# A change to a kernel

A Trainium2 kernel in raw Bass. Each change is traced through the code before it is run; then its result is given, and at the end why.

## The inputs

From the reference program:

~~~python
kernel_name = 'mk_perceiver_d2_seqx_r2_989c77'
~~~

The reference program's inputs, by name, type and shape:

~~~text
x: float32 [1, 512, 512]
ctx_1024: float32 [1, 8192, 512]
L0_xattn_W_Q: float32 [512, 512]
L0_xattn_b_Q: float32 [512]
L0_xattn_W_K: float32 [512, 512]
L0_xattn_b_K: float32 [512]
L0_xattn_W_V: float32 [512, 512]
L0_xattn_b_V: float32 [512]
L0_xattn_W_O: float32 [512, 512]
L0_xattn_b_O: float32 [512]
L0_attn_W_in: float32 [512, 512]
L0_attn_Kx: float32 [256, 1, 3]
L0_attn_Kz: float32 [256, 1, 3]
L0_attn_W_xproj: float32 [48, 256]
L0_attn_W_dt: float32 [256, 32]
L0_attn_b_dt: float32 [256]
L0_attn_A_log: float32 [256, 8]
L0_attn_D: float32 [256]
L0_attn_W_out: float32 [512, 512]
L0_ffn_wg: float32 [512, 8]
L0_ffn_W1: float32 [8, 512, 2048]
L0_ffn_b1: float32 [8, 2048]
L0_ffn_W2: float32 [8, 2048, 512]
L0_ffn_b2: float32 [8, 512]
L1_xattn_in_proj_weight: float32 [1536, 512]
L1_xattn_in_proj_bias: float32 [1536]
L1_xattn_out_w: float32 [512, 512]
L1_xattn_out_b: float32 [512]
L1_attn_Wq: float32 [512, 512]
L1_attn_Wk: float32 [512, 512]
L1_attn_Wv: float32 [512, 512]
L1_attn_Wb: float32 [512, 4]
L1_attn_conv_q: float32 [4, 512]
L1_attn_conv_k: float32 [4, 512]
L1_attn_conv_v: float32 [4, 512]
L1_attn_g_rms: float32 [128]
L1_attn_Wo: float32 [512, 512]
L1_attn_ln_g: float32 [512]
L1_attn_ln_b: float32 [512]
L1_ffn_router_w: float32 [8, 512]
L1_ffn_router_b: float32 [8]
L1_ffn_gate_w: float32 [8, 2048, 512]
L1_ffn_up_w: float32 [8, 2048, 512]
L1_ffn_down_w: float32 [8, 512, 2048]
~~~

## The kernel

This version passes the check below. Parts that the changes do not touch are left out, as marked.

~~~python
from contextlib import ExitStack
import concourse.bass as bass
from concourse import mybir
F32 = mybir.dt.float32
F32R = mybir.dt.float32r
I32 = mybir.dt.int32
U32 = mybir.dt.uint32
ALU = mybir.AluOpType
ACT = mybir.ActivationFunctionType
X = mybir.AxisListType.X
P = 128
TOK, D = 512, 512
TT, KD = TOK // P, D // P
# ... lines 14 to 16 left out
KT = KEYS // P
HEADS, DH = 16, 32
EPS = 1e-5
INNER, DSTATE, DTRANK = 256, 8, 32
DHEADS = 4
CONV = 4
EXPERTS, FF = 8, 2048
CAPACITY = int(TOK / EXPERTS * 1.25) + 1
# ... lines 25 to 31 stand in the diff
        self.sem, self.unit, self.total, self.base = sem, unit, 0, 0
    def up(self):
        self.total += self.unit
        return self.sem, self.unit
    def at(self, n):
        assert n > 0
        return self.sem, self.base + n * self.unit
    def all(self):
        assert self.total > 0
        return self.sem, self.total
class Core:
    def __init__(self, nc, ctx):
        self.nc, self.ctx = nc, ctx
        self.pe, self.act, self.dve, self.pool, self.sp = nc.tensor, nc.scalar, nc.vector, nc.gpsimd, nc.sync
        self.free, self.made = {1: [], 16: []}, 0
        self.psum = ctx.enter_context(nc.psum_tensor("psum", [P, 8, 512], F32))
        self.bank = [self.psum[:, b, :] for b in range(8)]
    def semaphore(self, stage, name, unit=1):
        if not self.free[unit]:
            self.made += 1
            self.free[unit].append(Signal(self.ctx.enter_context(self.nc.semaphore(f"{name}_{self.made}")), unit))
        s = self.free[unit].pop(0)
        s.base = s.total
        stage.callback(self.free[unit].append, s)
        return s
    def signals(self, stage, names):
# ... lines 58 to 63 stand in the diff
        self.nc.all_engine_barrier()
    def sb(self, stack, name, shape, dtype=F32):
        return stack.enter_context(self.nc.sbuf_tensor(name, shape, dtype))
def product(pe, out, lhs, rhs, start, stop):
    pe.matmul(out, lhs[0], rhs[0], start=start, stop=False)
    pe.matmul(out, lhs[0], rhs[1], start=False, stop=False)
    return pe.matmul(out, lhs[1], rhs[0], start=False, stop=stop)
class ProjectContext:
    ORDER = (("k", 0), ("v", 0), ("k", 1), ("v", 1))
    def __init__(self, c, A, S, x, const):
        self.c, self.A, self.S, self.x, self.const = c, A, S, x, const
    def run(self):
        c = self.c
        with ExitStack() as st:
            self.raw = c.sb(st, "w_raw", [P, 2, KD, D])
            self.w = {n: [c.sb(st, f"w{n}_{part}", [P, 2, KD, D], F32R) for part in ("high", "low")] for n in "kv"}
            self.bk = c.sb(st, "bk", [P, 2, KD])
            self.bv = c.sb(st, "bv", [P, 2, D])
# ... lines 82 to 92 stand in the diff
            self.products(c.pe)
# ... lines 94 to 100 stand in the diff
        A, S = self.A, self.S
        def load_chunk(n):
            if n:
                sp.wait_ge(*self.ctx_low.at(n))
            sp.dma_start(self.cx[:], A["ctx"][n * P:(n + 1) * P, :].rearrange("p (k n) -> p k n", k=KD)).then_inc(*self.ctx_in.up())
        load_chunk(0)
        for i, (n, l) in enumerate(self.ORDER):
            if i > 1:
                sp.wait_ge(*self.w_low.at(i - 1))
            sp.dma_start(self.raw[:, i % 2], A["w" + n][l]).then_inc(*self.w_in[i].up())
            if i == 1:
                for layer in range(2):
                    sp.dma_start(self.bk[:, layer], A["bk"][layer]).then_inc(*self.bias_in.up())
# ... lines 114 to 119 stand in the diff
                    load_chunk(n + 1)
                sp.wait_ge(*self.v_added.at((2 * n + l + 1) * 4))
                sp.dma_start(
                    S["v"][l].rearrange("h p t d -> p h (t d)")[:, :, n * (CHUNK // P) * DH:(n + 1) * (CHUNK // P) * DH],
                    self.vrow[:, l].rearrange("p h t d -> p h (t d)")).then_inc(*self.v_out[l].up())
    def products(self, pe):
        w, cparts, bank = self.w, self.cparts, self.c.bank
# ... lines 127 to 146 left out
    def highs_and_key_stores(self, act):
# ... lines 148 to 158 left out
        for n in range(NCHUNK):
            for l in range(2):
                for b in range(KD):
# ... lines 162 to 165 left out
                    act.activation(self.kparts[:, b, 0, :], self.c.bank[b], ACT.Identity, bias=self.bk[:, l, b:b + 1]).then_inc(*self.k_high.up())
                    act.wait_ge(*self.k_high.at(step))
                    act.wait_ge(*self.k_low.at(step))
                    for part in range(2):
                        act.dma_start(self.S["k"][l, part, b * P:(b + 1) * P, n * CHUNK:(n + 1) * CHUNK], self.kparts[:, b, part, :].bitcast(F32)).then_inc(*self.k_out[b].up())
# ... lines 171 to 176 stand in the diff
        dve.wait_ge(*self.bias_in.at(4))
# ... lines 178 to 191 left out
class Normalize:
    def __init__(self, c, st, x, name):
        self.c, self.x = c, x
        self.rows = c.sb(st, name + "_rows", [P, TT, D])
        self.cols = c.sb(st, name + "_cols", [P, KD, TOK])
        self.stats = c.sb(st, name + "_stats", [P, TT, 6])
        self.mv = c.sb(st, name + "_mv", [P, TT, 2])
        self.std = c.sb(st, name + "_std", [P, TT, 2])
        self.stat, self.root, self.row, self.turned, self.col = c.signals(st, f"{name}_stat {name}_root {name}_row {name}_turned {name}_col")
# ... lines 201 to 227 left out
        last = pe.matmul(bank, w[:, k, b * P:(b + 1) * P], xt[:, k, :], start=k == 0, stop=k == KD - 1)
    return last
class CrossAttention:
    KROWS = 3 * DH + 1
    QUADS, PARTS = KT // 4, 4
# ... lines 233 to 236 left out
    FIRST_BANK, OUT_BANK, SUM_BANK = 3, 6, 7
    def __init__(self, c, A, S, x, l):
        self.c, self.A, self.S, self.x, self.l = c, A, S, x, l
# ... lines 240 to 249 left out
    def run(self):
# ... lines 251 to 298 left out
        for at, which in ((0, 0), (1, 1), (2, 0)):
# ... lines 300 to 304 left out
        for at, which in ((0, 0), (1, 0), (2, 1)):
# ... lines 306 to 333 left out
    def loads(self, sp):
# ... lines 335 to 353 left out
    def on_pe(self, pe):
        c, ks, qs, vs, pt, bank = self.c, self.ks, self.qs, self.vs, self.pt, self.c.bank
# ... lines 356 to 398 left out
        def head(h):
            has_next = h + 1 < HEADS
            tiles = list(range(KT)) if has_next else []
# ... lines 402 to 427 left out
            for quad in range(2, self.QUADS):
                by_pool = quad - 1 in self.pool_quads(h)
# ... lines 430 to 483 left out
    def on_dve(self, dve):
        bank = self.c.bank
# ... lines 486 to 518 left out
        for h in range(HEADS):
            done, has_next = 0, h + 1 < HEADS
            for quad in range(self.QUADS):
                upto = KT if quad == self.QUADS - 3 else min(KT, done + self.first_tiles(quad))
# ... lines 523 to 543 left out
    def on_pool(self, pool):
        pt, step = self.pt, 0
        for h in range(HEADS):
            for quad in self.pool_quads(h):
                pool.wait_ge(*self.exp.at(h * KT + 4 * quad + 4))
                tiles = [4 * quad + j for j in range(4)]
# ... lines 550 to 560 left out
class SelectiveScan:
    CB, TAPS, RING = INNER // P, 3, 3
    STEPS = DSTATE * CB
    def __init__(self, c, A, x):
        self.c, self.A, self.x = c, A, x
    def run(self):
# ... lines 567 to 603 left out
    def loads(self, sp):
        sp.dma_start(self.chan[:], self.A["chan"]).then_inc(*self.chan_in.up())
        sp.dma_start(self.w_x[:], self.A["w_xproj"]).then_inc(*self.chan_in.up())
        sp.dma_start(self.w_in[:], self.A["w_in"]).then_inc(*self.w_in_in.up())
        sp.dma_start(self.w_dt[:], self.A["w_dt"]).then_inc(*self.w_dt_in.up())
        sp.dma_start(self.w_out[:], self.A["w_out"]).then_inc(*self.w_out_in.up())
    def on_pe(self, pe):
        c, CB, bank = self.c, self.CB, self.c.bank
# ... lines 612 to 655 left out
    def on_act(self, act):
        c, CB, bank = self.c, self.CB, self.c.bank
        self.norm.on_act(act)
        def silu(b):
# ... lines 660 to 694 left out
        c, CB, bank, chan = self.c, self.CB, self.c.bank, self.chan
# ... lines 696 to 738 left out
    def on_pool(self, pool):
# ... lines 740 to 759 left out
class Router:
    def __init__(self, c, st, l, norm, wr, br):
        n = f"route{l}_"
        self.c, self.norm, self.wr, self.br = c, norm, wr, br
        self.logits = c.sb(st, n + "logits", [P, TT, EXPERTS])
        self.best = c.sb(st, n + "best", [P, TT, 8])
        self.index = c.sb(st, n + "index", [P, TT, 8], U32)
        self.indexf = c.sb(st, n + "indexf", [P, TT, 8])
        self.hot = c.sb(st, n + "hot", [P, TT, 2, EXPERTS])
        self.rank = c.sb(st, f"rank{l}", [P, TT, EXPERTS])
        self.count = c.sb(st, f"count{l}", [P, EXPERTS])
        self.scored, self.logit, self.top, self.indexed, self.hot_made = c.signals(st, f"{n}scored {n}logit {n}top {n}indexed {n}hot")
        self.chosen_made, self.counted, self.rank_made = c.signals(st, f"{n}chosen {n}counted {n}rank")
# ... lines 773 to 785 left out
    def best_on_dve(self, dve):
# ... lines 787 to 797 left out
        for t in range(TT):
            for j in range(2):
                dve.tensor_scalar(self.hot[:, t, j, :], self.c.iota[:, 0:EXPERTS], self.indexf[:, t, j:j + 1], None, ALU.is_equal).then_inc(*self.hot_made.up())
        dve.wait_ge(*self.hot_made.at(2 * TT))
    def ranks_on_dve(self, dve):
        dve.wait_ge(*self.counted.at(1))
        dve.tensor_copy(self.count[:], self.c.bank[6][:, 0:EXPERTS]).then_inc(*self.rank_made.up())
# ... lines 805 to 818 stand in the diff
            n = f"moe{l}_"
            self.wr = c.sb(st, f"wr{l}", [P, KD, EXPERTS])
            self.br = c.sb(st, f"br{l}", [P, TT, EXPERTS])
# ... lines 822 to 827 stand in the diff
                self.tile_of = c.sb(st, "tile_of", [P, 4, EXPERTS])
                self.owner = c.sb(st, "owner", [1, TILES1, EXPERTS])
                self.ownerf = c.sb(st, "ownerf", [1, TILES1])
# ... lines 831 to 858 stand in the diff
                self.plan_on_pe(c.pe, self.router.hot[:, :, 0, :])
                self.plan_top1_on_act(c.act)
            else:
                c.sp.dma_start(self.wr[:], self.A["moe1_router"]).then_inc(*self.router_in.up())
                for t in range(TT):
                    c.sp.dma_start(self.br[:, t, :], self.A["moe1_router_b"].partition_broadcast(P)).then_inc(*self.router_in.up())
# ... lines 865 to 875 stand in the diff
        self.norm.on_pe(pe)
        self.router.scores_on_pe(pe)
        pe.wait_ge(*(self.router.chosen_made.at(1) if self.two else self.router.hot_made.at(2 * TT)))
# ... lines 879 to 883 left out
    def plan_top2_on_act(self, act):
        self.norm.on_act(act)
        act.wait_ge(*self.plan.at(1))
        act.activation(self.small[:, 0, :], self.small[:, 0, :], ACT.Exp).then_inc(*self.exped.up())
    def plan_top1_on_dve(self, dve):
        router, prod, hot, plan = self.router, self.prod, self.router.hot[:, :, 0, :], self.plan
        dve.memset(self.br[:], 0.0).then_inc(*self.zeroed.up())
        self.norm.on_dve(dve)
        dve.wait_ge(*self.zeroed.at(1))
        router.best_on_dve(dve)
        router.ranks_on_dve(dve)
        for t in range(TT):
            dve.tensor_scalar(prod[:, t, :], router.logits[:, t, :], router.best[:, t, 0:1], None, ALU.subtract).then_inc(*plan.up())
        total, weight, r, e, valid, slot = (self.small[:, k, :] for k in range(6))
# ... lines 898 to 905 left out
        dve.tensor_tensor(prod[:], hot, self.c.iota[:, None, 0:EXPERTS].to_broadcast([P, TT, EXPERTS]), ALU.mult).then_inc(*plan.up())
        dve.wait_ge(*plan.at(TT + 5))
        dve.tensor_reduce(e, prod[:], X, ALU.add).then_inc(*plan.up())
        dve.tensor_scalar(valid, r, float(CAPACITY), None, ALU.is_le).then_inc(*plan.up())
# ... lines 910 to 920 stand in the diff
        self.norm.on_dve(dve)
        router.best_on_dve(dve)
        dve.tensor_tensor(self.chosen[:], router.hot[:, :, 0, :], router.hot[:, :, 1, :], ALU.add).then_inc(*router.chosen_made.up())
        router.ranks_on_dve(dve)
        d, w1, w2, slot1, slot2 = (self.small[:, k, :] for k in range(5))
# ... lines 926 to 932 left out
        need, end, start, _ = (self.tile_of[:, k, :] for k in range(4))
# ... lines 934 to 953 left out
        dve.tensor_tensor(self.owner[:], end[0:1, None, :].to_broadcast([1, TILES1, EXPERTS]),
                          c.iota[0:1, 0:TILES1, None].to_broadcast([1, TILES1, EXPERTS]), ALU.is_le).then_inc(*plan.up())
        dve.wait_ge(*plan.at(13 + TT))
        dve.tensor_reduce(self.ownerf[:], self.owner[:], X, ALU.add).then_inc(*plan.up())
        dve.wait_ge(*plan.at(14 + TT))
# ... lines 959 to 974 stand in the diff
                g = j * self.pieces + w
# ... lines 976 to 997 stand in the diff
            for i in range(JB):
# ... lines 999 to 1064 stand in the diff
            act.wait_ge(*self.raw_in[g % self.RAW].at(g // self.RAW + 1))
# ... lines 1066 to 1210 stand in the diff
    return bank.rearrange("p (h n) -> p h n", h=DHEADS)
def flat(a):
    return a.rearrange("p h n -> p (h n)")
class DeltaRule:
    STEPS = (LEVELS - 1) * TT
    def __init__(self, c, A, x):
        self.c, self.A, self.x = c, A, x
    def run(self):
# ... lines 1219 to 1273 left out
    def loads(self, sp):
        for to, n, landed in zip(self.w, "qkvo", self.w_in):
            sp.dma_start(to[:], self.A["d_w" + n]).then_inc(*landed.up())
        sp.dma_start(self.taps[:], self.A["d_taps"]).then_inc(*self.small_in.up())
        sp.dma_start(self.wb[:], self.A["d_wb"]).then_inc(*self.small_in.up())
        sp.dma_start(self.g_rms[:], self.A["d_rms"]).then_inc(*self.small_in.up())
        sp.dma_start(self.ln[:, 0, :], self.A["d_lng"].partition_broadcast(P)).then_inc(*self.small_in.up())
        sp.dma_start(self.ln[:, 1, :], self.A["d_lnb"].partition_broadcast(P)).then_inc(*self.small_in.up())
# ... lines 1282 to 1289 left out
    def features_on_pe(self, pe):
        bank, cols = self.c.bank, self.norm.cols
# ... lines 1292 to 1316 left out
    def features_on_act(self, act):
        bank = self.c.bank
        def silu(n):
# ... lines 1320 to 1336 left out
        bank, taps = self.c.bank, self.taps
# ... lines 1338 to 1375 left out
        c, bank = self.c, self.c.bank
# ... lines 1377 to 1433 left out
        bank = self.c.bank
# ... lines 1435 to 1445 left out
        c, bank = self.c, self.c.bank
# ... lines 1447 to 1491 left out
        bank = self.c.bank
# ... lines 1493 to 1515 left out
        bank = self.c.bank
# ... lines 1517 to 1526 left out
        bank = self.c.bank
# ... lines 1528 to 1549 left out
    def output_on_pe(self, pe):
        bank, cols = self.c.bank, self.norm.cols
# ... lines 1552 to 1599 left out
def perceiver(nc, A, out):
    with ExitStack() as ctx:
        c = Core(nc, ctx)
# ... lines 1603 to 1629 stand in the diff
    i, j = np.arange(P)[:, None], np.arange(P)[None, :]
    level = [(i // (2 << n) == j // (2 << n)) & ((i >> n) % 2 == 1) & ((j >> n) % 2 == 0) for n in range(LEVELS)]
    parts = {
# ... lines 1633 to 1638 stand in the diff
def arrange(np, x, ctx_1024, **w):
    def rows(a, k=None):
# ... lines 1641 to 1650 left out
    A = {
# ... lines 1652 to 1696 left out
~~~

## The check

Each version is built for the chip and then run in the instruction-level simulator with its race detector on. The run must end, and the outputs must be finite and agree with the reference within bounds. A version can fail by a data race, a semaphore race, a deadlock, NaN or inf, wrong values, a read of memory that it has not written, or a refusal by the build. The simulator fills memory that was never written with NaN and refuses most reads of bytes that still belong to an earlier tile.

## Change 1, to the kernel above

~~~diff
--- before.py
+++ after.py
@@ -25,7 +25,7 @@
 FT = FF // P
 FB = FF // 512
 LEVELS = 7
-BY_POOL_0, BY_POOL_1 = (5,), (8, 10)
+BY_POOL_0, BY_POOL_1 = (1, 4, 7), (1, 4, 7, 10)
 TILES1 = (2 * TOK + EXPERTS * (P - 1)) // P
 class Signal:
     def __init__(self, sem, unit):
@@ -58,6 +58,8 @@
         return [self.semaphore(stage, n) for n in names.split()]
     def landings(self, stage, names):
         return [self.semaphore(stage, n, 16) for n in names.split()]
+    def pool_landings(self, names):
+        return [Signal(self.ctx.enter_context(self.nc.semaphore(f"{n}_{self.made}_pool")), 16) for n in names.split()]
     def barrier(self):
         for engine in (self.pe, self.act, self.dve, self.pool, self.sp):
             engine.drain()
@@ -82,11 +84,14 @@
             self.cx = c.sb(st, "cx", [P, KD, CHUNK])
             self.cparts = c.sb(st, "cparts", [P, 2, 2, KD, CHUNK], F32R)
             self.kparts = c.sb(st, "kparts", [P, 4, 2, CHUNK], F32R)
+            self.nothing = c.sb(st, "nothing", [P, D])
             self.vrow = c.sb(st, "vrow", [P, 2, HEADS, CHUNK // P, DH])
             self.w_high, self.w_low, self.ctx_high, self.ctx_low = c.signals(st, "w_high w_low ctx_high ctx_low")
             self.k_made, self.v_made, self.k_high, self.k_low, self.v_added = c.signals(st, "k_made v_made k_high k_low v_added")
             self.w_in = c.landings(st, "w_in_0 w_in_1 w_in_2 w_in_3")
             self.ctx_in, self.bias_in, self.x_in = c.landings(st, "ctx_in bias_in x_in")
+            self.zeroed, = c.signals(st, "zeroed")
+            self.zeros_out, = c.landings(st, "zeros_out")
             self.k_out = c.landings(st, "k_out_0 k_out_1 k_out_2 k_out_3")
             self.v_out = c.landings(st, "v_out_0 v_out_1")
             self.loads_and_stores(c.sp)
@@ -94,7 +99,7 @@
             self.highs_and_key_stores(c.act)
             self.lows_and_values(c.dve)
             self.context_lows(c.pool)
-            for s in (self.x_in, *self.k_out, *self.v_out):
+            for s in (self.x_in, self.zeros_out, *self.k_out, *self.v_out):
                 c.sp.wait_ge(*s.all())
             c.barrier()
     def loads_and_stores(self, sp):
@@ -114,6 +119,11 @@
                     sp.dma_start(self.bv[:, layer], A["bv"][layer].partition_broadcast(P)).then_inc(*self.bias_in.up())
         sp.dma_start(self.const[:], A["constants"]).then_inc(*self.x_in.up())
         sp.dma_start(self.x[:], A["x"].rearrange("(t p) d -> p t d", p=P)).then_inc(*self.x_in.up())
+        sp.wait_ge(*self.zeroed.at(1))
+        for t in range(TILES1):
+            sp.dma_start(S["x_slots"][t * P:(t + 1) * P, :], self.nothing[:]).then_inc(*self.zeros_out.up())
+        for t in range(TT):
+            sp.dma_start(S["y_slots"][(EXPERTS + t) * P:(EXPERTS + t + 1) * P, :], self.nothing[:]).then_inc(*self.zeros_out.up())
         for n in range(NCHUNK):
             for l in range(2):
                 if l == 1 and n + 1 < NCHUNK:
@@ -171,6 +181,7 @@
             if n + 1 < NCHUNK:
                 split_chunk(n + 1)
     def lows_and_values(self, dve):
+        dve.memset(self.nothing[:], 0.0).then_inc(*self.zeroed.up())
         for i, (n, l) in enumerate(self.ORDER):
             dve.wait_ge(*self.w_high.at(i + 1))
             dve.tensor_tensor(self.w[n][1][:, l], self.raw[:, i % 2], self.w[n][0][:, l].bitcast(F32), ALU.subtract).then_inc(*self.w_low.up())
@@ -805,14 +816,15 @@
         dve.tensor_copy(self.rank[:], self.c.bank[5][:, 0:TT * EXPERTS].rearrange("p (t e) -> p t e", t=TT)).then_inc(*self.rank_made.up())
         dve.wait_ge(*self.rank_made.at(2))
 class Experts:
-    AHEAD, OUT_BANK, JB = 3, 2, FT // FB
-    def __init__(self, c, A, x, l):
-        self.c, self.A, self.x, self.l = c, A, x, l
+    AHEAD, RAW, CUT, JB = 3, 6, 4, FT // FB
+    TURN_BANK, X_BANK, OUT_BANK = 4, 6, 7
+    def __init__(self, c, A, S, x, l):
+        self.c, self.A, self.S, self.x, self.l = c, A, S, x, l
         self.two = l == 1
         self.tiles = TILES1 if self.two else EXPERTS
         self.pieces = (3 if self.two else 2) * FB
-        self.RAW, self.CUT = (6, 4) if self.two else (4, 4)
         self.by_pool = BY_POOL_1 if self.two else BY_POOL_0
+        self.choices = 2 if self.two else 1
     def run(self):
         c, l = self.c, self.l
         with ExitStack() as st:
@@ -822,6 +834,7 @@
             self.small = c.sb(st, f"small{l}", [P, 6, TT])
             self.prod = c.sb(st, f"prod{l}", [P, TT, EXPERTS])
             self.chosen = c.sb(st, f"chosen{l}", [P, TT, EXPERTS])
+            self.row_of = c.sb(st, f"row_of{l}", [P, self.choices, TT], U32)
             self.norm = Normalize(c, st, self.x, f"ln_m{l}")
             self.router = Router(c, st, l, self.norm, self.wr, self.br)
             if self.two:
@@ -831,28 +844,27 @@
                 self.owneri = c.sb(st, "owneri", [1, TILES1], I32)
             self.raw = c.sb(st, n + "raw", [P, self.RAW, KD, 512])
             self.cut = c.sb(st, n + "cut", [P, self.CUT, 2, KD, 512], F32R)
-            self.xparts = c.sb(st, n + "xparts", [P, 2, TT, D], F32R)
-            self.sel = c.sb(st, n + "sel", [P, TT, P], F32R)
-            self.selw = c.sb(st, n + "selw", [P, TT, P])
-            self.sel2 = c.sb(st, n + "sel2", [P, TT, P])
-            self.selwt = c.sb(st, n + "selwt", [P, TOK])
-            self.slots = c.sb(st, n + "slots", [P, P])
-            self.xg = c.sb(st, n + "xg", [P, 2, KD, P], F32R)
+            self.xrow = c.sb(st, n + "xrow", [P, 2, D])
+            self.xg = c.sb(st, n + "xg", [P, 2, 2, KD, P], F32R)
             self.h = c.sb(st, n + "h", [P, FF])
             self.ht = c.sb(st, n + "ht", [P, 2, FT, P], F32R)
-            self.yrow = c.sb(st, n + "yrow", [P, D])
+            self.yrow = c.sb(st, n + "yrow", [P, 2, D])
             if not self.two:
-                self.bias1 = c.sb(st, n + "bias1", [P, FT])
-                self.bias2 = c.sb(st, n + "bias2", [P, D])
+                self.bias1 = c.sb(st, n + "bias1", [P, EXPERTS, FT])
+                self.bias2 = c.sb(st, n + "bias2", [P, 2, D])
                 self.act_out = c.sb(st, n + "act_out", [P, 2, self.JB, P])
-                self.bias_in, = c.landings(st, "expert_bias_in")
+                self.bias1_in, = c.landings(st, "bias1_in")
+                self.bias2_in = c.landings(st, "bias2_in_0 bias2_in_1")
             self.router_in, = c.landings(st, "router_in")
+            self.x_sent, *self.y_back = c.pool_landings("x_sent y_back_0 y_back_1 y_back_2 y_back_3")
             self.raw_in = c.landings(st, " ".join(f"raw_in_{r}" for r in range(self.RAW)))
-            self.zeroed, self.plan, self.exped, self.slot_made = c.signals(st, "zeroed plan exped slot_made")
-            self.xn_high, self.xn_low, self.high, self.low_dve, self.low_pool = c.signals(st, "xn_high xn_low piece_high piece_low_dve piece_low_pool")
-            self.slots_set, self.hot, self.gathered, self.xg_copied = c.signals(st, "slots_set slot_hot gathered xg_copied")
+            self.xrow_in = c.landings(st, "xrow_in_0 xrow_in_1")
+            self.y_out = c.landings(st, "y_out_0 y_out_1")
+            self.zeroed, self.plan, self.exped, self.slot_made, self.rows_known = c.signals(st, "zeroed plan exped slot_made rows_known")
+            self.high, self.low_dve, self.low_pool = c.signals(st, "piece_high piece_low_dve piece_low_pool")
+            self.x_turned, self.xg_high, self.xg_low = c.signals(st, "x_turned xg_high xg_low")
             self.used, self.silu, self.h_done, self.h_turned, self.gelu, self.ht_high, self.ht_low = c.signals(st, "piece_used silu_done h_done h_turned gelu_done ht_high ht_low")
-            self.y_done, self.w_turned, self.w_copied, self.scattered, self.x_added = c.signals(st, "y_done weights_turned weights_copied scattered x_added")
+            self.y_done, self.x_added = c.signals(st, "y_done x_added")
             if not self.two:
                 c.sp.dma_start(self.wr[:], self.A["moe0_router"]).then_inc(*self.router_in.up())
                 self.plan_top1_on_dve(c.dve)
@@ -865,11 +877,11 @@
                 self.plan_top2_on_dve(c.dve)
                 self.plan_on_pe(c.pe, self.chosen)
                 self.plan_top2_on_act(c.act)
-            self.loads(c.sp)
+            self.loads_and_stores(c.sp)
+            self.on_pool(c.pool)
             self.on_pe(c.pe)
             self.on_act(c.act)
             self.on_dve(c.dve)
-            self.on_pool(c.pool)
             c.barrier()
     def plan_on_pe(self, pe, chosen):
         pe.wait_ge(*self.router_in.all())
@@ -910,11 +922,14 @@
         dve.wait_ge(*plan.at(TT + 7))
         dve.scalar_tensor_tensor(slot, e, float(P), r, ALU.mult, ALU.add).then_inc(*plan.up())
         dve.wait_ge(*plan.at(TT + 8))
+        dve.scalar_tensor_tensor(slot, slot, -1.0, self.c.spare[:], ALU.add, ALU.subtract).then_inc(*plan.up())
+        dve.wait_ge(*plan.at(TT + 9))
         dve.tensor_tensor(slot, slot, valid, ALU.mult).then_inc(*plan.up())
-        dve.wait_ge(*plan.at(TT + 9))
-        dve.tensor_scalar(slot, slot, -1.0, None, ALU.add).then_inc(*plan.up())
         dve.wait_ge(*plan.at(TT + 10))
-        self.pos, self.gate = [slot], [weight]
+        dve.tensor_tensor(slot, slot, self.c.spare[:], ALU.add).then_inc(*plan.up())
+        dve.wait_ge(*plan.at(TT + 11))
+        dve.tensor_copy(self.row_of[:, 0, :], slot).then_inc(*self.rows_known.up())
+        self.gate = [weight]
     def plan_top2_on_dve(self, dve):
         c, router, prod, plan = self.c, self.router, self.prod, self.plan
         dve.wait_ge(*self.router_in.all())
@@ -959,16 +974,22 @@
         dve.tensor_scalar(self.ownerf[:], self.ownerf[:], float(EXPERTS - 1), None, ALU.min).then_inc(*plan.up())
         dve.wait_ge(*plan.at(15 + TT))
         dve.tensor_copy(self.owneri[:], self.ownerf[:]).then_inc(*self.slot_made.up())
-        dve.wait_ge(*self.slot_made.at(1))
-        self.pos, self.gate = [slot1, slot2], [w1, w2]
+        dve.tensor_copy(self.row_of[:, 0, :], slot1).then_inc(*self.rows_known.up())
+        dve.tensor_copy(self.row_of[:, 1, :], slot2).then_inc(*self.rows_known.up())
+        self.gate = [w1, w2]
     def low_done(self, g):
         by_pool = g % self.pieces in self.by_pool
         nth = sum((v % self.pieces in self.by_pool) == by_pool for v in range(g + 1))
         return (self.low_pool if by_pool else self.low_dve).at(nth)
-    def loads(self, sp):
-        n = f"moe{self.l}_w"
+    def loads_and_stores(self, sp):
+        n, xs, ys = f"moe{self.l}_w", self.S["x_slots"], self.S["y_slots"]
+        def store(j):
+            sp.wait_ge(*self.y_done.at(j + 1))
+            sp.dma_start(ys[j * P:(j + 1) * P, :], self.yrow[:, j % 2, :]).then_inc(*self.y_out[j % 2].up())
         if self.two:
             sp.wait_ge(*self.slot_made.at(1))
+        else:
+            sp.dma_start(self.bias1[:], self.A["moe0_b1"].rearrange("(e p) f -> p e f", p=P)).then_inc(*self.bias1_in.up())
         for j in range(self.tiles):
             expert = sp.value_load(self.owneri[0:1, j:j + 1], min_val=0, max_val=EXPERTS - 1) if self.two else j
             for w in range(self.pieces):
@@ -976,22 +997,50 @@
                 if g >= self.RAW:
                     sp.wait_ge(*self.low_done(g - self.RAW))
                 sp.dma_start(self.raw[:, g % self.RAW], self.A[n][bass.ds((expert * self.pieces + w) * P, P), :].rearrange("p (k n) -> p k n", k=KD)).then_inc(*self.raw_in[g % self.RAW].up())
+                if w == (5 if j == 0 else 0):
+                    if j == 0:
+                        sp.wait_ge(*self.x_sent.at(TT * self.choices))
+                    if j > 1:
+                        sp.wait_ge(*self.x_turned.at(j - 1))
+                    sp.dma_start(self.xrow[:, j % 2, :], xs[j * P:(j + 1) * P, :]).then_inc(*self.xrow_in[j % 2].up())
+                    if not self.two:
+                        if j > 1:
+                            sp.wait_ge(*self.y_done.at(j - 1))
+                        sp.dma_start(self.bias2[:, j % 2, :], self.A["moe0_b2"][j * P:(j + 1) * P, :]).then_inc(*self.bias2_in[j % 2].up())
+                if j and w == self.pieces - 3:
+                    store(j - 1)
+        store(self.tiles - 1)
+    def on_pool(self, pool):
+        pool.wait_ge(*self.norm.row.at(TT))
+        pool.wait_ge(*self.rows_known.at(self.choices))
+        for n in range(self.choices):
+            for t in range(TT):
+                pool.indirect_dma_start(self.S["x_slots"], bass.IndirectOffsetOnAxis(ap=self.row_of[:, n, t:t + 1], axis=0), self.norm.rows[:, t, :], None).then_inc(*self.x_sent.up())
+        for g in range(self.tiles * self.pieces):
+            if g % self.pieces in self.by_pool:
+                pool.wait_ge(*self.high.at(g + 1))
+                pool.tensor_tensor(self.cut[:, g % self.CUT, 1], self.raw[:, g % self.RAW], self.cut[:, g % self.CUT, 0].bitcast(F32), ALU.subtract).then_inc(*self.low_pool.up())
+        for s in self.y_out:
+            pool.wait_ge(*s.all())
+        pool.wait_ge(*self.x_turned.at(self.tiles))
+        for t in range(TT):
+            for n in range(self.choices):
+                pool.indirect_dma_start(self.back(t, n), None, self.S["y_slots"][0:(TILES1 if self.two else EXPERTS + TT) * P, :], bass.IndirectOffsetOnAxis(ap=self.row_of[:, n, t:t + 1], axis=0)).then_inc(*self.y_back[t].up())
+    def back(self, t, n):
+        return (self.norm.rows[:, t, :], self.norm.cols[:, t, :])[n]
     def on_pe(self, pe):
-        c, bank, xg, ht, cut, JB = self.c, self.c.bank, self.xg, self.ht, self.cut, self.JB
-        def gather(j):
-            pe.wait_ge(*self.hot.at((j + 1) * TT * (5 if self.two else 2)))
+        c, bank, ht, cut, JB = self.c, self.c.bank, self.ht, self.cut, self.JB
+        def turn_x(j):
+            pe.wait_ge(*self.xrow_in[j % 2].at(j // 2 + 1))
             if j:
-                pe.wait_ge(*self.x_added.at(TT * j - 1))
-                pe.wait_ge(*self.w_copied.at(j))
-            for part in range(2):
-                for k in range(KD):
-                    for t in range(TT):
-                        last = pe.matmul(bank[6 + part][:, k * P:(k + 1) * P], self.xparts[:, part, t, k * P:(k + 1) * P], self.sel[:, t, :], start=t == 0, stop=t == TT - 1)
-            last.then_inc(*self.gathered.up())
-        def into_hidden(g, to):
+                pe.wait_ge(*self.xg_low.at(j))
+            for k in range(KD):
+                last = pe.transpose(bank[self.X_BANK][:, k * P:(k + 1) * P], self.xrow[:, j % 2, k * P:(k + 1) * P], c.ident[:])
+            last.then_inc(*self.x_turned.up())
+        def into_hidden(j, g, to):
             pe.wait_ge(*self.low_done(g))
             for k in range(KD):
-                last = product(pe, to, [xg[:, part, k, :] for part in range(2)], [cut[:, g % self.CUT, part, k, :] for part in range(2)], k == 0, k == KD - 1)
+                last = product(pe, to, [self.xg[:, j % 2, part, k, :] for part in range(2)], [cut[:, g % self.CUT, part, k, :] for part in range(2)], k == 0, k == KD - 1)
             last.then_inc(*self.used.up())
         def out_of_hidden(g, db):
             pe.wait_ge(*self.low_done(g))
@@ -999,66 +1048,43 @@
                 f = db * JB + i
                 last = product(pe, bank[self.OUT_BANK], [ht[:, part, f, :] for part in range(2)], [cut[:, g % self.CUT, part, i, :] for part in range(2)], f == 0, f == FT - 1)
             last.then_inc(*self.used.up())
-        def scatter(j, t):
-            pe.matmul(bank[6 + t % 2], self.selwt[:, t * P:(t + 1) * P], self.yrow[:], start=True, stop=True).then_inc(*self.scattered.up())
         def turn_hidden(j, fb):
             pe.wait_ge(*self.h_done.at(FB * j + fb + 1))
             if fb >= 2:
                 pe.wait_ge(*self.ht_low.at(FB * j + fb - 1))
             for i in range(JB):
-                last = pe.transpose(bank[4 + fb % 2][:, i * P:(i + 1) * P], self.h[:, (fb * JB + i) * P:(fb * JB + i + 1) * P], c.ident[:])
+                last = pe.transpose(bank[self.TURN_BANK + fb % 2][:, i * P:(i + 1) * P], self.h[:, (fb * JB + i) * P:(fb * JB + i + 1) * P], c.ident[:])
             last.then_inc(*self.h_turned.up())
-        def turn_weights(j):
-            pe.wait_ge(*self.x_added.at(TT * (j + 1)))
-            for t in range(TT):
-                last = pe.transpose(bank[7][:, t * P:(t + 1) * P], self.selw[:, t, :], c.ident[:])
-            last.then_inc(*self.w_turned.up())
         def tile(j):
             g, per = j * self.pieces, self.pieces // FB - 1
-            pe.wait_ge(*self.xg_copied.at(2 * (j + 1)))
+            pe.wait_ge(*self.xg_low.at(j + 1))
             for fb in range(FB):
-                if fb >= 2:
-                    pe.wait_ge(*self.h_done.at(FB * j + fb - 1))
-                into_hidden(g + per * fb, bank[2 * (fb % 2)])
-                if fb == 2:
-                    turn_weights(j)
                 if self.two:
-                    into_hidden(g + per * fb + 1, bank[2 * (fb % 2) + 1])
-                if fb == 0:
-                    if j:
-                        pe.wait_ge(*self.y_done.at(j))
-                    else:
-                        pe.wait_ge(*self.zeroed.at(2 if self.two else 3))
-                    scatter(j - 1, 0)
-                    scatter(j - 1, 1)
+                    if fb >= 2:
+                        pe.wait_ge(*self.h_done.at(FB * j + fb - 1))
+                    into_hidden(j, g + 2 * fb, bank[2 * (fb % 2)])
+                    into_hidden(j, g + 2 * fb + 1, bank[2 * (fb % 2) + 1])
                 else:
+                    into_hidden(j, g + fb, bank[fb])
+                if fb:
                     turn_hidden(j, fb - 1)
-                if fb == 1:
-                    for t in range(2, TT):
-                        pe.wait_ge(*self.x_added.at(TT * j + t - 1))
-                        scatter(j - 1, t)
             if j + 1 < self.tiles:
-                gather(j + 1)
-            pe.wait_ge(*self.h_done.at(FB * (j + 1)))
+                turn_x(j + 1)
+            if j:
+                pe.wait_ge(*self.y_done.at(j))
             for db in range(FB):
-                pe.wait_ge(*self.ht_low.at(FB * j + db + 1))
+                if db + 1 < FB:
+                    pe.wait_ge(*self.ht_low.at(FB * j + db + 1))
+                else:
+                    pe.wait_ge(*self.ht_low.at(FB * (j + 1)))
                 out_of_hidden(g + self.pieces - FB + db, db)
                 if db == 0:
                     turn_hidden(j, FB - 1)
-        pe.wait_ge(*self.xn_low.at(1))
-        gather(0)
+        turn_x(0)
         for j in range(self.tiles):
             tile(j)
-        pe.wait_ge(*self.y_done.at(self.tiles))
-        pe.wait_ge(*self.w_copied.at(self.tiles))
-        for t in range(TT):
-            if t >= 2:
-                pe.wait_ge(*self.x_added.at(TT * self.tiles + t - 1))
-            scatter(self.tiles - 1, t)
     def on_act(self, act):
         bank, JB, last_piece = self.c.bank, self.JB, self.tiles * self.pieces
-        act.wait_ge(*self.norm.row.at(TT))
-        act.copy(self.xparts[:, 0], self.norm.rows[:]).then_inc(*self.xn_high.up())
         def high(g):
             if g >= last_piece:
                 return
@@ -1066,145 +1092,102 @@
             if g >= self.CUT:
                 act.wait_ge(*self.used.at(g - self.CUT + 1))
             act.copy(self.cut[:, g % self.CUT, 0], self.raw[:, g % self.RAW]).then_inc(*self.high.up())
-        def copy_gathered(j):
-            act.wait_ge(*self.gathered.at(j + 1))
-            for part in range(2):
-                act.copy(self.xg[:, part], bank[6 + part].rearrange("p (k n) -> p k n", k=KD)).then_inc(*self.xg_copied.up())
+        def x_high(j):
+            act.wait_ge(*self.x_turned.at(j + 1))
+            act.copy(self.xg[:, j % 2, 0], bank[self.X_BANK].rearrange("p (k n) -> p k n", k=KD)).then_inc(*self.xg_high.up())
         def leave_hidden(j, fb):
-            b, part = bank[2 * (fb % 2)], self.h[:, fb * 512:(fb + 1) * 512]
             if self.two:
                 act.wait_ge(*self.used.at(j * self.pieces + 2 * fb + 1))
-                act.activation(part, b, ACT.Silu).then_inc(*self.silu.up())
-            else:
-                act.wait_ge(*self.used.at(j * self.pieces + fb + 1))
-                act.copy(part, b).then_inc(*self.h_done.up())
-        def load_biases(j):
-            if j:
-                act.wait_ge(*self.y_done.at(j))
-            act.dma_start(self.bias1[:], self.A["moe0_b1"][j * P:(j + 1) * P, :]).then_inc(*self.bias_in.up())
-            act.dma_start(self.bias2[:], self.A["moe0_b2"][j * P:(j + 1) * P, :]).then_inc(*self.bias_in.up())
+                act.activation(self.h[:, fb * 512:(fb + 1) * 512], bank[2 * (fb % 2)], ACT.Silu).then_inc(*self.silu.up())
         def leave_turned(j, fb):
-            b, to = bank[4 + fb % 2], self.ht[:, 0, fb * JB:(fb + 1) * JB, :]
+            b = bank[self.TURN_BANK + fb % 2]
             act.wait_ge(*self.h_turned.at(FB * j + fb + 1))
             if self.two:
-                act.copy(to, b.rearrange("p (j n) -> p j n", j=JB)).then_inc(*self.ht_high.up())
+                act.copy(self.ht[:, 0, fb * JB:(fb + 1) * JB, :], b.rearrange("p (j n) -> p j n", j=JB)).then_inc(*self.ht_high.up())
                 return
-            if fb == 0:
-                act.wait_ge(*self.bias_in.at(2 * (j + 1)))
+            if FB * j + fb >= 2:
+                act.wait_ge(*self.ht_low.at(FB * j + fb - 1))
             for i in range(JB):
-                act.activation(self.act_out[:, fb % 2, i, :], b[:, i * P:(i + 1) * P], ACT.Gelu, bias=self.bias1[:, fb * JB + i:fb * JB + i + 1]).then_inc(*self.gelu.up())
-            act.wait_ge(*self.gelu.at((FB * j + fb + 1) * JB))
-            act.copy(to, self.act_out[:, fb % 2]).then_inc(*self.ht_high.up())
-        def copy_weights(j):
-            act.wait_ge(*self.w_turned.at(j + 1))
-            act.copy(self.selwt[:], bank[7]).then_inc(*self.w_copied.up())
+                act.activation(self.act_out[:, fb % 2, i, :], b[:, i * P:(i + 1) * P], ACT.Gelu, bias=self.bias1[:, j, fb * JB + i:fb * JB + i + 1]).then_inc(*self.gelu.up())
+        if not self.two:
+            act.wait_ge(*self.bias1_in.at(1))
         for g in range(self.AHEAD):
             high(g)
-        copy_gathered(0)
+        x_high(0)
         for j in range(self.tiles):
             g, per = j * self.pieces + self.AHEAD, self.pieces // FB - 1
             for fb in range(FB):
-                high(g + per * fb)
-                if fb == 2 and self.two:
-                    copy_weights(j)
-                if self.two:
-                    high(g + per * fb + 1)
+                for i in range(per):
+                    high(g + per * fb + i)
                 leave_hidden(j, fb)
-                if fb == 2 and not self.two:
-                    copy_weights(j)
-                if fb == 0 and not self.two:
-                    load_biases(j)
                 if fb:
                     leave_turned(j, fb - 1)
             if j + 1 < self.tiles:
-                copy_gathered(j + 1)
+                x_high(j + 1)
             for db in range(FB):
                 high(g + self.pieces - FB + db)
                 if db == 0:
                     leave_turned(j, FB - 1)
     def on_dve(self, dve):
-        bank, JB, slots, last_piece = self.c.bank, self.JB, self.slots, self.tiles * self.pieces
-        dve.wait_ge(*self.xn_high.at(1))
-        dve.tensor_tensor(self.xparts[:, 1], self.norm.rows[:], self.xparts[:, 0].bitcast(F32), ALU.subtract).then_inc(*self.xn_low.up())
-        dve.tensor_copy(slots[:], self.c.iota[:]).then_inc(*self.slots_set.up())
-        dve.memset(self.selwt[:], 0.0).then_inc(*self.zeroed.up())
-        dve.memset(self.yrow[:], 0.0).then_inc(*self.zeroed.up())
-        dve.wait_ge(*self.slots_set.at(1))
+        bank, JB, last_piece = self.c.bank, self.JB, self.tiles * self.pieces
         def low(g):
             if g >= last_piece or g % self.pieces in self.by_pool:
                 return
             dve.wait_ge(*self.high.at(g + 1))
             dve.tensor_tensor(self.cut[:, g % self.CUT, 1], self.raw[:, g % self.RAW], self.cut[:, g % self.CUT, 0].bitcast(F32), ALU.subtract).then_inc(*self.low_dve.up())
-        def select(j, t):
-            pos, gate, made = self.pos, self.gate, (j * TT + t) * (5 if self.two else 2)
-            dve.tensor_scalar(self.sel[:, t, :], slots[:], pos[0][:, t:t + 1], None, ALU.is_equal).then_inc(*self.hot.up())
-            dve.tensor_scalar(self.selw[:, t, :], slots[:], pos[0][:, t:t + 1], gate[0][:, t:t + 1], ALU.is_equal, ALU.mult).then_inc(*self.hot.up())
-            if self.two:
-                dve.tensor_scalar(self.sel2[:, t, :], slots[:], pos[1][:, t:t + 1], gate[1][:, t:t + 1], ALU.is_equal, ALU.mult).then_inc(*self.hot.up())
-                dve.wait_ge(*self.hot.at(made + 1))
-                dve.scalar_tensor_tensor(self.sel[:, t, :], slots[:], pos[1][:, t:t + 1], self.sel[:, t, :].bitcast(F32), ALU.is_equal, ALU.add).then_inc(*self.hot.up())
-                dve.wait_ge(*self.hot.at(made + 3))
-                dve.tensor_tensor(self.selw[:, t, :], self.selw[:, t, :], self.sel2[:, t, :], ALU.add).then_inc(*self.hot.up())
-        def next_tile(j):
-            dve.wait_ge(*self.w_turned.at(j))
-            dve.wait_ge(*self.hot.at(j * TT * (5 if self.two else 2)))
-            dve.tensor_scalar(slots[:], slots[:], float(P), None, ALU.add).then_inc(*self.slots_set.up())
-            dve.wait_ge(*self.slots_set.at(j + 1))
-            for t in range(TT):
-                select(j, t)
+        def x_low(j):
+            dve.wait_ge(*self.xg_high.at(j + 1))
+            dve.tensor_tensor(self.xg[:, j % 2, 1], bank[self.X_BANK].rearrange("p (k n) -> p k n", k=KD), self.xg[:, j % 2, 0].bitcast(F32), ALU.subtract).then_inc(*self.xg_low.up())
         def leave_hidden(j, fb):
             part = self.h[:, fb * 512:(fb + 1) * 512]
-            dve.wait_ge(*self.silu.at(FB * j + fb + 1))
-            dve.wait_ge(*self.used.at(j * self.pieces + 2 * fb + 2))
-            dve.tensor_tensor(part, part, bank[2 * (fb % 2) + 1], ALU.mult).then_inc(*self.h_done.up())
+            if self.two:
+                dve.wait_ge(*self.silu.at(FB * j + fb + 1))
+                dve.wait_ge(*self.used.at(j * self.pieces + 2 * fb + 2))
+                dve.tensor_tensor(part, part, bank[2 * (fb % 2) + 1], ALU.mult).then_inc(*self.h_done.up())
+            else:
+                dve.wait_ge(*self.used.at(j * self.pieces + fb + 1))
+                dve.tensor_copy(part, bank[fb]).then_inc(*self.h_done.up())
         def leave_turned(j, fb):
             high, to = self.ht[:, 0, fb * JB:(fb + 1) * JB, :], self.ht[:, 1, fb * JB:(fb + 1) * JB, :]
-            source = bank[4 + fb % 2].rearrange("p (j n) -> p j n", j=JB) if self.two else self.act_out[:, fb % 2]
+            if self.two:
+                source = bank[self.TURN_BANK + fb % 2].rearrange("p (j n) -> p j n", j=JB)
+            else:
+                source = self.act_out[:, fb % 2]
+                dve.wait_ge(*self.gelu.at((FB * j + fb + 1) * JB))
+                dve.tensor_copy(high, source).then_inc(*self.ht_high.up())
             dve.wait_ge(*self.ht_high.at(FB * j + fb + 1))
             dve.tensor_tensor(to, source, high.bitcast(F32), ALU.subtract).then_inc(*self.ht_low.up())
-        def add_to_x(j, t):
-            dve.wait_ge(*self.scattered.at(TT * j + t + 1))
-            dve.tensor_tensor(self.x[:, t, :], bank[6 + t % 2], self.x[:, t, :], ALU.add).then_inc(*self.x_added.up())
-        for t in range(TT):
-            select(0, t)
         for g in range(self.AHEAD):
             low(g)
+        x_low(0)
         for j in range(self.tiles):
             g, per = j * self.pieces + self.AHEAD, self.pieces // FB - 1
             for fb in range(FB):
-                low(g + per * fb)
-                if fb == 2 and self.two and j + 1 < self.tiles:
-                    next_tile(j + 1)
-                if self.two:
-                    low(g + per * fb + 1)
-                    leave_hidden(j, fb)
-                if fb == 2 and not self.two and j + 1 < self.tiles:
-                    next_tile(j + 1)
-                if fb == 0:
-                    add_to_x(j, 0)
-                    add_to_x(j, 1)
-                else:
+                for i in range(per):
+                    low(g + per * fb + i)
+                leave_hidden(j, fb)
+                if fb:
                     leave_turned(j, fb - 1)
-                if fb == 1:
-                    add_to_x(j, 2)
-                    add_to_x(j, 3)
+            if j + 1 < self.tiles:
+                x_low(j + 1)
             for db in range(FB):
                 low(g + self.pieces - FB + db)
                 if db == 0:
                     leave_turned(j, FB - 1)
+            if j > 1:
+                dve.wait_ge(*self.y_out[j % 2].at(j // 2))
             dve.wait_ge(*self.used.at((j + 1) * self.pieces))
             if self.two:
-                dve.tensor_copy(self.yrow[:], bank[self.OUT_BANK]).then_inc(*self.y_done.up())
+                dve.tensor_copy(self.yrow[:, j % 2, :], bank[self.OUT_BANK]).then_inc(*self.y_done.up())
             else:
-                dve.wait_ge(*self.bias_in.at(2 * (j + 1)))
-                dve.tensor_tensor(self.yrow[:], bank[self.OUT_BANK], self.bias2[:], ALU.add).then_inc(*self.y_done.up())
-        for t in range(TT):
-            add_to_x(self.tiles, t)
-    def on_pool(self, pool):
-        for g in range(self.tiles * self.pieces):
-            if g % self.pieces in self.by_pool:
-                pool.wait_ge(*self.high.at(g + 1))
-                pool.tensor_tensor(self.cut[:, g % self.CUT, 1], self.raw[:, g % self.RAW], self.cut[:, g % self.CUT, 0].bitcast(F32), ALU.subtract).then_inc(*self.low_pool.up())
+                dve.wait_ge(*self.bias2_in[j % 2].at(j // 2 + 1))
+                dve.tensor_tensor(self.yrow[:, j % 2, :], bank[self.OUT_BANK], self.bias2[:, j % 2, :], ALU.add).then_inc(*self.y_done.up())
+        for t in range(TT):
+            dve.wait_ge(*self.y_back[t].at(self.choices))
+            for n in range(self.choices):
+                if n:
+                    dve.wait_ge(*self.x_added.at(t * self.choices + n))
+                dve.scalar_tensor_tensor(self.x[:, t, :], self.back(t, n), self.gate[n][:, t:t + 1], self.x[:, t, :], ALU.mult, ALU.add).then_inc(*self.x_added.up())
 def over_heads(mask):
     return mask[:, None, :].to_broadcast([P, DHEADS, P])
 def heads_of(bank):
@@ -1603,27 +1586,29 @@
         scratch = {
             "k": nc.dram_tensor("k_parts", [2, 2, D, KEYS], F32, kind="Internal").ap(),
             "v": nc.dram_tensor("v_heads", [2, HEADS, P, KT, DH], F32, kind="Internal").ap(),
+            "x_slots": nc.dram_tensor("x_slots", [TILES1 * P, D], F32, kind="Internal").ap(),
+            "y_slots": nc.dram_tensor("y_slots", [TILES1 * P, D], F32, kind="Internal").ap(),
             "q": nc.dram_tensor("q_parts", [2, 2, D, TOK], F32, kind="Internal").ap(),
         }
         x = c.sb(ctx, "x_rows", [P, TT, D])
         const = c.sb(ctx, "constants", [P, CONST_COLS])
-        c.ident, c.ones, c.iota, c.upto, c.lower, c.level0, c.fold, c.pick = (
-            const[:, CONST_AT[n][0]:CONST_AT[n][1]] for n in ("ident", "ones", "iota", "upto", "lower", "level0", "fold", "pick"))
+        c.ident, c.ones, c.iota, c.upto, c.lower, c.level0, c.fold, c.pick, c.spare = (
+            const[:, CONST_AT[n][0]:CONST_AT[n][1]] for n in ("ident", "ones", "iota", "upto", "lower", "level0", "fold", "pick", "spare"))
         c.level_t = [const[:, CONST_AT["level_t"][0] + k * P:CONST_AT["level_t"][0] + (k + 1) * P] for k in range(LEVELS)]
         ProjectContext(c, A, scratch, x, const).run()
         CrossAttention(c, A, scratch, x, 0).run()
         SelectiveScan(c, A, x).run()
-        Experts(c, A, x, 0).run()
+        Experts(c, A, scratch, x, 0).run()
         CrossAttention(c, A, scratch, x, 1).run()
         DeltaRule(c, A, x).run()
-        Experts(c, A, x, 1).run()
+        Experts(c, A, scratch, x, 1).run()
         with ExitStack() as st:
             stored, = c.landings(st, "stored")
             nc.sync.dma_start(out.rearrange("(t p) d -> p t d", p=P), x[:]).then_inc(*stored.up())
             nc.sync.wait_ge(*stored.all())
 CONST_AT, CONST_COLS = {}, 0
 for _name, _cols in (("ident", P), ("ones", P), ("iota", P), ("upto", P), ("lower", P), ("level0", P),
-                     ("level_t", LEVELS * P), ("fold", DH), ("pick", DSTATE * P)):
+                     ("level_t", LEVELS * P), ("fold", DH), ("pick", DSTATE * P), ("spare", TT)):
     CONST_AT[_name] = (CONST_COLS, CONST_COLS + _cols)
     CONST_COLS += _cols
 def constants(np):
@@ -1633,6 +1618,7 @@
         "ident": i == j, "ones": i + j >= 0, "iota": j + 0 * i, "upto": i <= j, "lower": i > j, "level0": level[0],
         "level_t": np.concatenate([m.T for m in level], 1),
         "fold": i % DH == j[:, :DH],
+        "spare": (EXPERTS + j[:, :TT]) * P + i,
         "pick": np.concatenate([(i == s) & (j >= 0) for s in range(DSTATE)], 1),
     }
     return np.concatenate([parts[n].astype(np.float32) for n in CONST_AT], 1)
~~~

### Trace

1. Hunks in order.
- `BY_POOL_0/1` become (1,4,7) and (1,4,7,10).
- `pool_landings` makes fresh unit-16 semaphores.
- `ProjectContext` adds `nothing`, `zeroed`, `zeros_out` and 19 zero stores into `x_slots` and `y_slots`.
- `Experts` takes `S`. RAW is 6 and CUT 4; banks are TURN 4/5, X 6, OUT 7. `sel*`, `xparts` and `slots` go; `row_of`, double `xrow`, `xg`, `yrow`, `bias2` and a whole `bias1` come.
- The plans produce `row_of`. SP loads `xrow` and stores `yrow`. Pool scatters first and gathers last.
- PE turns rows, ACT/DVE split them, and DVE adds gated results to `x`.
- Two DRAM tensors and the constant `spare` are added.

2. Constants: FB=4, FT=16, JB=4, TILES1=2040//128=15. Pieces are 8 (moe0) and 12 (moe1). `spare` is `(EXPERTS + j[:, :TT]) * P + i`, shape [128,4], values 1024..1535. `CONST_AT` has it last with TT columns; `parts` is joined in `CONST_AT` order, so its place in the dict is harmless. It lands with `x_in`, which SP waits for before the barrier.

3. Is the top-1 row right, and is each in-place step ordered? `slot = e*128 + r` is increment TT+8. After `plan.at(TT + 8)` comes `(slot + -1) - spare` (TT+9), then times `valid` (TT+10), then plus `spare` (TT+11), each behind its wait. A kept token gets e*128+r-1, the old `pos`. A dropped one gets its own row 1024..1535. CAPACITY is 81, so a tile never overflows. All numbers are small integers, exact in fp32, and the copy to U32 is exact.

4. Top-2: `tensor_copy(self.row_of[:, 0, :], slot1)` lost the `slot_made.at(1)` wait in front. The DVE has already waited `plan.at(15 + TT)`, so every plan increment up to that count precedes the copy. The lines making `slot1` are left out; the old `select` compared it with `iota` from 0, so it is zero-based.

5. Are all DRAM bytes written before a read? The 15 zero stores cover `x_slots` rows 0..1919. The four cover `y_slots` rows 1024..1535. The memset of `nothing` precedes through `sp.wait_ge(*self.zeroed.at(1))`, and `zeros_out` is waited in full. moe0 stores y tiles 0..7 (rows 0..1023), and its gather slice is `(EXPERTS + TT) * P` = 1536 rows: all written. moe1 stores 15 tiles and slices 1920. Unfilled `x_slots` rows in moe1 keep moe0's finite rows; no token gathers their results. A dropped token gathers zero, so its contribution is zero.

6. Scatter: Pool waits `norm.row.at(TT)` and `rows_known.at(choices)`, then issues 4 or 8 indirect DMAs. The Trainium skill, in "DMA: Bandwidth & Descriptors", demands unique indices within one scatter. Rows are unique within and across DMAs, since a tile slot belongs to one token and the two choices differ. SP waits for `x_sent.at(TT * self.choices)`, the full total, so no partial count is trusted. The DMAs write disjoint rows; a detector judging whole access patterns rather than rows would see an overlap, a residual doubt.

7. Gather destinations `norm.rows` and `norm.cols`: who may still read them? The scatter read `rows`. SP waited for all `x_sent` before `xrow`, later stored y, and Pool waits `y_out` on both parities. `s.all()` is full because `loads_and_stores` is built before `on_pool`. PE's router reads of `cols` precede its turns, and Pool waits `x_turned.at(self.tiles)`; the skill gives matmul completion in program order. Shapes: `cols[:, t, :]` is [128,512], as is `rows[:, t, :]`.

8. Gather semaphores: `y_back[t]` takes one or two DMAs, and the wait is for 16 or 32, the total. In moe1, t=1, n=1 waits `x_added.at(3)`, the increment of t=1, n=0. That closes the in-place `x` chain. Gates are old values on the same engine, and the DVE has already waited for later `plan` counts: `plan.at(TT + 11)` in moe0, `plan.at(15 + TT)` in moe1.

9. `xrow` slots. Load j>1 waits `x_turned.at(j - 1)`, which is turn j-2. PE waits `xrow_in[j % 2].at(j // 2 + 1)`: j=0→1, j=7→4, j=14→8. Two loads never share a semaphore in flight. `bias2` j waits `y_done.at(j - 1)`, tile j-2 finished. `yrow` j>1 waits `y_out[j % 2].at(j // 2)`: j=2→1, j=14→7, precisely store j-2.

10. Does bank 6 collide? Its reader of router counts finishes before `rows_known`, upstream of `xrow` and `turn_x(0)`. `turn_x(j)` waits `xg_low.at(j)`; DVE's low follows ACT's `xg_high`, so both readers are done and never read together. `xg[j % 2]` is rewritten only after turn j, issued behind the products of tile j-2.

11. Banks 0..3. moe0 uses `bank[fb]` with no direct wait; `turn_hidden(j, 3)` waited `h_done.at(4j+4)` before tile j+1. moe1 at fb 2,3 waits `h_done(4j+fb-1)`; fb 0,1 use the same earlier wait. Banks 4/5: fb=0 and 1 follow the last `ht_low.at(4(j+1))`; fb=2 waits 4j+1, fb=3 waits 4j+2. Bank 7: `y_done.at(j)` stands before `out_of_hidden`.

12. `act_out`: item m=4j+fb waits `ht_low.at(m-1)`, releasing m-2, the same parity. DVE waits `gelu.at((m+1)*4)`, copies high, waits `ht_high.at(m+1)`, subtracts. `ht_high` rises on only one engine per stage. `bias1` is waited with `bias1_in.at(1)`, and its view [P,8,16] matches.

13. Can the queues lock? moe0, j=0: SP loads pieces 0..5 freely, then waits x_sent, which needs only the plan. PE turns 0; ACT made high 0..2; DVE low 0 and 2, Pool 1. Before turn 1, SP needs piece 8, hence low 2: available. Middle: SP at tile j, w=5 waits `y_done(j)`. Pieces to 8j+5 are loaded; DVE before y of tile j-1 needs low up to 8j+2, whose high needs used 8j-1, all behind loaded pieces; turn j needs `xrow` j, issued at w=0. moe1: `xrow` j+1 follows piece 12j+12, needing low 12j+6; ACT has made highs to 12j+10 before `x_high(j+1)`. Store waits at w=9 with pieces to 12j+9 loaded, more than 12j+2. Last tile: `high` and `low` return past the end; `store(self.tiles - 1)` needs y only.

14. Raw and cut: load g waits `low_done(g-6)`; the nth count is per engine, e.g. g=9 in moe0 is the fourth Pool piece (1,4,7,9). High g waits `used.at(g-3)`, freeing slot g-4. Both hold for pieces split over Pool and DVE.

15. Space in moe0: raw 49152, cut 65536, xrow 4096, xg 8192, h 8192, ht 16384, yrow 4096, bias1 512, bias2 4096, act_out 4096, norm 16384, about 1700 small, x 8192, constants 10896. That is about 201.5 thousand bytes against about 212,800, fitting. Operands: `x_low` takes one PSUM and one SBUF input, and Pool touches only SBUF.

16. `pool_landings` names use `self.made`, not raised there. If no new signal is made between the two stages, both use one name. Whether a repeated name is refused is not visible, and DeltaRule's signals are left out.

17. Weighing: no printed line fails. The riskiest new access is the gather into `norm.rows` and `norm.cols`; `pool.wait_ge(*s.all())` with `x_turned.at(self.tiles)` closes it. Remaining doubts are how unordered disjoint scatters are judged, and the semaphore names. The forecast is a pass.

Verdict before the run: it passes the check (chance of passing: 78 in 100).

### Result

The version passed the check. It also gave the right result on a Trainium2 chip.

## Why change 1 passed

A near version produced NaN or inf:

~~~text
NonfiniteError: x_slots has 48128 nan elements, 73.4375%
~~~

From that version to this one (the hunks that bear on the fault; 3 others are left out):

~~~diff
--- before.py
+++ after.py
@@ -85,4 +85,5 @@
             self.cparts = c.sb(st, "cparts", [P, 2, 2, KD, CHUNK], F32R)
             self.kparts = c.sb(st, "kparts", [P, 4, 2, CHUNK], F32R)
+            self.nothing = c.sb(st, "nothing", [P, D])
             self.vrow = c.sb(st, "vrow", [P, 2, HEADS, CHUNK // P, DH])
             self.w_high, self.w_low, self.ctx_high, self.ctx_low = c.signals(st, "w_high w_low ctx_high ctx_low")
@@ -90,4 +91,6 @@
             self.w_in = c.landings(st, "w_in_0 w_in_1 w_in_2 w_in_3")
             self.ctx_in, self.bias_in, self.x_in = c.landings(st, "ctx_in bias_in x_in")
+            self.zeroed, = c.signals(st, "zeroed")
+            self.zeros_out, = c.landings(st, "zeros_out")
             self.k_out = c.landings(st, "k_out_0 k_out_1 k_out_2 k_out_3")
             self.v_out = c.landings(st, "v_out_0 v_out_1")
@@ -97,5 +100,5 @@
             self.lows_and_values(c.dve)
             self.context_lows(c.pool)
-            for s in (self.x_in, *self.k_out, *self.v_out):
+            for s in (self.x_in, self.zeros_out, *self.k_out, *self.v_out):
                 c.sp.wait_ge(*s.all())
             c.barrier()
@@ -117,4 +120,9 @@
         sp.dma_start(self.const[:], A["constants"]).then_inc(*self.x_in.up())
         sp.dma_start(self.x[:], A["x"].rearrange("(t p) d -> p t d", p=P)).then_inc(*self.x_in.up())
+        sp.wait_ge(*self.zeroed.at(1))
+        for t in range(TILES1):
+            sp.dma_start(S["x_slots"][t * P:(t + 1) * P, :], self.nothing[:]).then_inc(*self.zeros_out.up())
+        for t in range(TT):
+            sp.dma_start(S["y_slots"][(EXPERTS + t) * P:(EXPERTS + t + 1) * P, :], self.nothing[:]).then_inc(*self.zeros_out.up())
         for n in range(NCHUNK):
             for l in range(2):
@@ -174,4 +182,5 @@
                 split_chunk(n + 1)
     def lows_and_values(self, dve):
+        dve.memset(self.nothing[:], 0.0).then_inc(*self.zeroed.up())
         for i, (n, l) in enumerate(self.ORDER):
             dve.wait_ge(*self.w_high.at(i + 1))
@@ -993,8 +1000,4 @@
                 if w == (5 if j == 0 else 0):
                     if j == 0:
-                        if not self.two:
-                            sp.wait_ge(*self.zeroed.at(2))
-                            for t in range(TT):
-                                sp.dma_start(ys[(EXPERTS + t) * P:(EXPERTS + t + 1) * P, :], self.nothing[:]).then_inc(*self.spare_out.up())
                         sp.wait_ge(*self.x_sent.at(TT * self.choices))
                     if j > 1:
~~~

The easiest break is `sp.dma_start(self.xrow[:, j % 2, :], xs[j * P:(j + 1) * P, :])`. It reads all 128 rows of a tile, while the scatter writes only rows that own a token.

The added `sp.dma_start(S["x_slots"][t * P:(t + 1) * P, :], self.nothing[:])`, run for 15 tiles in `ProjectContext`, gives every row a value first. The memset precedes it through `sp.wait_ge(*self.zeroed.at(1))`. Adding `self.zeros_out` to the final waits puts the zeros down before any scatter.

The near version zeroed only the spare `y_slots` rows, inside `Experts`, and never `x_slots`. Its message counts 48128 NaN elements at 73.4375%, so the read covered 65536 elements, one [128, 512] tile. That is 94 unwritten rows and 34 filled ones. The message does not name the load; it is likely an early tile of the first expert stage.

The deciding rule comes from the checker: memory never written is filled with NaN, and here a DMA's read of it as float32 is refused. The code explains why the values do not matter. Row p of a tile yields only row p of its result, and no token gathers an unfilled slot.

The spare `y_slots` rows do matter, since a dropped top-1 token gathers one. Both versions zero those.

The trace in hindsight. The forecast was right. Step 5 decided it: 15 zero stores cover `x_slots` rows 0..1919, four cover `y_slots` rows 1024..1535, and `zeros_out` is waited in full.

One statement there is false: "Unfilled `x_slots` rows in moe1 keep moe0's finite rows". Rows that moe0 never scattered to, such as 1536..1919, hold the zeros.

The numbers in steps 8, 9, 13, 14 and 15 hold on a recount. Step 4 inferred zero-based slots from the removed `select`, with the lines making `slot1` left out; step 10 had no view of every bank 6 user. The result settles the doubts of steps 6 and 16: the disjoint scatters and the semaphore names were accepted. Space for `nothing` in `ProjectContext` was never summed.

To carry over. When a sparse scatter into DRAM is read back as whole tiles, check that every row of each tile is written before the first load, even rows whose results nothing uses, and that the fill is complete before the scatter starts.
